# Prologue rescheduling across ACT, PE and DVE: split layer-norm moments, a deferred K residue part, early key-block matmul, clock-warming matmuls and activation-table preloads

A Trainium2 kernel in raw Bass, reviewed for correctness before it was run.

## The reference

~~~python
import numpy as np
import jax
import jax.numpy as jnp
def _softmax(x, axis=-1):
    return jax.nn.softmax(x, axis=axis)
def _gelu(x):
    return jax.nn.gelu(x, approximate=True)
def _silu(x):
    return jax.nn.silu(x)
def _sigmoid(x):
    return jax.nn.sigmoid(x)
def _layernorm(x, axis=-1, eps=1e-05):
    m = jnp.mean(x, axis=axis, keepdims=True)
    v = jnp.var(x, axis=axis, keepdims=True)
    return (x - m) / jnp.sqrt(v + eps)
def _scatter_add(tgt, idx, src, axis=0):
    return tgt.at[idx].add(src)
def _segment_sum(src, seg, n):
    return jax.ops.segment_sum(src, seg, n)
kernel_name = 'mk_prb_d1_jaxref_r8_a6d265'
def setup_inputs(seed: int=0):
    np.random.seed(seed)
    _w = jnp.asarray
    def _L0_attn_setup():
        import jax, jax.numpy as jnp
        import numpy as np
        DIM = 128
        HEADS = 16
        DIM_HEAD = DIM // HEADS
        LATENT = DIM // 4
        SCALE = DIM_HEAD ** (-0.5)
        key = jax.random.key(seed)
        ks = jax.random.split(key, 8)
        B, S = (2, 256)
        init = lambda k, shape, fan_in: jax.random.normal(k, shape, jnp.float32) * fan_in ** (-0.5)
        return {'x': jax.random.normal(ks[0], (B, S, DIM), jnp.float32), 'Wq': init(ks[1], (DIM, DIM), DIM), 'bq': jnp.zeros((DIM,), jnp.float32), 'Wl': init(ks[2], (DIM, LATENT), DIM), 'bl': jnp.zeros((LATENT,), jnp.float32), 'Wk': init(ks[3], (LATENT, DIM), LATENT), 'bk': jnp.zeros((DIM,), jnp.float32), 'Wv': init(ks[4], (LATENT, DIM), LATENT), 'bv': jnp.zeros((DIM,), jnp.float32), 'Wo': init(ks[5], (DIM, DIM), DIM), 'bo': jnp.zeros((DIM,), jnp.float32)}
    _L0_attn_in = _L0_attn_setup()
    def _L0_ffn_setup():
        import jax, jax.numpy as jnp
        import numpy as np
        H = 8
        QD = 32
        HALF = QD // 2
        DIMS = (32, 32)
        TOPK = 16
        DTK = 4
        EPS_BN = 1e-05
        EPS_NORM = 1e-12
        def _l2norm(x):
            n = jnp.linalg.norm(x, axis=-1, keepdims=True)
            return x / jnp.maximum(n, EPS_NORM)
        key = jax.random.key(seed)
        ks = jax.random.split(key, 6)
        B, S, D, O, E = (2, 64, 128, 128, 128)
        hidden_states = jax.random.normal(ks[0], (B, S, D), jnp.float32)
        Wq = jax.random.normal(ks[1], (D, H * QD), jnp.float32) * 0.02
        bq = jnp.zeros((H * QD,), jnp.float32)
        bn_gamma = jnp.ones((QD,), jnp.float32)
        bn_beta = jnp.zeros((QD,), jnp.float32)
        sub_key0 = jax.random.normal(ks[2], (DIMS[0], HALF), jnp.float32) * 0.02
        sub_key1 = jax.random.normal(ks[3], (DIMS[1], HALF), jnp.float32) * 0.02
        expert_down = jax.random.normal(ks[4], (E, D), jnp.float32) * 0.02
        expert_up = jax.random.normal(ks[5], (E, O), jnp.float32) * 0.02
        return {'hidden_states': hidden_states, 'Wq': Wq, 'bq': bq, 'bn_gamma': bn_gamma, 'bn_beta': bn_beta, 'sub_key0': sub_key0, 'sub_key1': sub_key1, 'expert_down': expert_down, 'expert_up': expert_up}
    _L0_ffn_in = _L0_ffn_setup()
    _d = {'L0_attn_x': _L0_attn_in['x'], 'L0_attn_Wq': _L0_attn_in['Wq'], 'L0_attn_bq': _L0_attn_in['bq'], 'L0_attn_Wl': _L0_attn_in['Wl'], 'L0_attn_bl': _L0_attn_in['bl'], 'L0_attn_Wk': _L0_attn_in['Wk'], 'L0_attn_bk': _L0_attn_in['bk'], 'L0_attn_Wv': _L0_attn_in['Wv'], 'L0_attn_bv': _L0_attn_in['bv'], 'L0_attn_Wo': _L0_attn_in['Wo'], 'L0_attn_bo': _L0_attn_in['bo'], 'L0_ffn_Wq': _L0_ffn_in['Wq'], 'L0_ffn_bq': _L0_ffn_in['bq'], 'L0_ffn_bn_gamma': _L0_ffn_in['bn_gamma'], 'L0_ffn_bn_beta': _L0_ffn_in['bn_beta'], 'L0_ffn_sub_key0': _L0_ffn_in['sub_key0'], 'L0_ffn_sub_key1': _L0_ffn_in['sub_key1'], 'L0_ffn_expert_down': _L0_ffn_in['expert_down'], 'L0_ffn_expert_up': _L0_ffn_in['expert_up']}
    _x0 = _d['L0_attn_x']
    _d['L0_attn_x'] = jax.random.normal(jax.random.fold_in(jax.random.key(seed), 1), (16, 256, 128), dtype=_x0.dtype)
    del _x0
    return _d
def reference(L0_attn_x, L0_attn_Wq, L0_attn_bq, L0_attn_Wl, L0_attn_bl, L0_attn_Wk, L0_attn_bk, L0_attn_Wv, L0_attn_bv, L0_attn_Wo, L0_attn_bo, L0_ffn_Wq, L0_ffn_bq, L0_ffn_bn_gamma, L0_ffn_bn_beta, L0_ffn_sub_key0, L0_ffn_sub_key1, L0_ffn_expert_down, L0_ffn_expert_up):
    def _L0_attn_ref(x, Wq, bq, Wl, bl, Wk, bk, Wv, bv, Wo, bo):
        import jax, jax.numpy as jnp
        import numpy as np
        DIM = 128
        HEADS = 16
        DIM_HEAD = DIM // HEADS
        LATENT = DIM // 4
        SCALE = DIM_HEAD ** (-0.5)
        B, S, D = x.shape
        H, Dh = (HEADS, DIM_HEAD)
        q = (x @ Wq + bq).reshape(B, S, H, Dh)
        latent = x @ Wl + bl
        k = (latent @ Wk + bk).reshape(B, S, H, Dh)
        v = (latent @ Wv + bv).reshape(B, S, H, Dh)
        scores = jnp.einsum('bihd,bjhd->bhij', q, k) * SCALE
        attn = jax.nn.softmax(scores, axis=-1)
        out = jnp.einsum('bhij,bjhd->bihd', attn, v).reshape(B, S, D)
        out = out @ Wo + bo
        return out
    def _L0_ffn_ref(hidden_states, Wq, bq, bn_gamma, bn_beta, sub_key0, sub_key1, expert_down, expert_up):
        import jax, jax.numpy as jnp
        import numpy as np
        H = 8
        QD = 32
        HALF = QD // 2
        DIMS = (32, 32)
        TOPK = 16
        DTK = 4
        EPS_BN = 1e-05
        EPS_NORM = 1e-12
        def _l2norm(x):
            n = jnp.linalg.norm(x, axis=-1, keepdims=True)
            return x / jnp.maximum(n, EPS_NORM)
        B, S, D = hidden_states.shape
        q = (hidden_states @ Wq + bq).reshape(B, S, H, QD)
        mean = q.mean(axis=(0, 1, 2))
        var = q.var(axis=(0, 1, 2))
        q = (q - mean) / jnp.sqrt(var + EPS_BN) * bn_gamma + bn_beta
        q0 = _l2norm(q[..., :HALF])
        q1 = _l2norm(q[..., HALF:])
        k0 = _l2norm(sub_key0)
        k1 = _l2norm(sub_key1)
        s0 = jnp.einsum('bshq,kq->bshk', q0, k0)
        s1 = jnp.einsum('bshq,kq->bshk', q1, k1)
        ts0, ti0 = jax.lax.top_k(s0, DTK)
        ts1, ti1 = jax.lax.top_k(s1, DTK)
        comb_s = (ts0[..., :, None] + ts1[..., None, :]).reshape(B, S, H, DTK * DTK)
        comb_i = (ti0[..., :, None] * DIMS[1] + ti1[..., None, :]).reshape(B, S, H, DTK * DTK)
        top_s, pos = jax.lax.top_k(comb_s, TOPK)
        idx = jnp.take_along_axis(comb_i, pos, axis=-1)
        w = jax.nn.softmax(top_s, axis=-1)
        down = expert_down[idx]
        up = expert_up[idx]
        eh = jnp.einsum('bshkd,bsd->bshk', down, hidden_states)
        eh = jax.nn.gelu(eh, approximate=False)
        out = jnp.einsum('bshko,bshk->bso', up, eh * w)
        return out
    x = L0_attn_x
    xn = _layernorm(x, axis=-1)
    x = x + _L0_attn_ref(xn, L0_attn_Wq, L0_attn_bq, L0_attn_Wl, L0_attn_bl, L0_attn_Wk, L0_attn_bk, L0_attn_Wv, L0_attn_bv, L0_attn_Wo, L0_attn_bo) + _L0_ffn_ref(xn, L0_ffn_Wq, L0_ffn_bq, L0_ffn_bn_gamma, L0_ffn_bn_beta, L0_ffn_sub_key0, L0_ffn_sub_key1, L0_ffn_expert_down, L0_ffn_expert_up)
    return x
_drawn_inputs = setup_inputs
def setup_inputs(seed=0):
    import zlib
    import numpy as np
    out = dict(_drawn_inputs(seed))
    spreads = {'L0_attn_bq': (0.0, 0.492),
     'L0_attn_bl': (0.0, 0.1),
     'L0_attn_bk': (0.0, 0.8),
     'L0_attn_bv': (0.0, 0.1),
     'L0_attn_bo': (0.0, 0.1),
     'L0_ffn_bq': (0.0, 0.8),
     'L0_ffn_bn_gamma': (1.0, 0.6),
     'L0_ffn_bn_beta': (0.0, 0.8)}
    factors = {'L0_ffn_Wq': 8.0,
     'L0_ffn_sub_key0': 8.0,
     'L0_ffn_sub_key1': 8.0,
     'L0_ffn_expert_down': 3.389,
     'L0_ffn_expert_up': 3.475}
    for name, (base, spread) in spreads.items():
        noise = np.random.default_rng([zlib.crc32(name.encode()), seed]).standard_normal(out[name].shape)
        drawn = base * np.exp(spread * noise) if base else spread * noise
        out[name] = jnp.asarray(drawn.astype(out[name].dtype))
    for name, factor in factors.items():
        out[name] = (out[name] * factor).astype(out[name].dtype)
    return out
~~~

## The kernel before

This version passed the check below.

Parts that the change does not touch are left out, as marked.

~~~python
from contextlib import ExitStack
import numpy as np
import concourse.bass as bass
from concourse import mybir
F32 = mybir.dt.float32
BF16 = mybir.dt.bfloat16
ALU = mybir.AluOpType
ACT = mybir.ActivationFunctionType
AX = mybir.AxisListType.X
P = 128
NEG = -1.0e20
C_ID, C_AVG, C_GRP = 0, 128, 256
C_ONE = C_GRP + 248
C_END = C_ONE + 32
def constants():
    c = np.zeros((P, C_END), np.float32)
    p = np.arange(P)
    c[p, C_ID + p] = 1.0
    c[:, C_AVG:C_AVG + P] = (p[:, None] % 32 == p[None, :] % 32) / 8.0
    c[p, C_GRP + 120 + p // 16] = 1.0
    c[:, C_ONE:C_END] = np.array([0x3F803F80], np.uint32).view(np.float32)
    return c
def program(nc, x, Wq, bq, Wl, bl, Wk, bk, Wv, bv, Wo, bo,
            fWq, fbq, gamma, beta, key0, key1, down, up, const, scratch, out):
    B, S, D = x.shape
    T = B * S
    NT = T // P
    CH = 512
    NC = T // CH
    TC = CH // P
    BT = S // P
    L = Wl.shape[1]
    H, DH = 16, 8
    NPAIR = H // 2
    SCALE = float(DH) ** -0.5
    VC = DH + 1
    VT = 2 * H * VC
    FH, FQ = 8, 32
    G = 2 * FH
    NK = 32
    TOP = 4
    KP = NK + TOP
    E = down.shape[0]
    TERMS = 6
    ROWS = TERMS * DH
    PARTS = 3
    RUNS = (((0, 0, 3), (3, 0, 1), (4, 0, 2)),
            ((0, 0, 2), (2, 0, 3), (5, 0, 1)))
    RING = 4
    LAG = 11
    LN_EPS, BN_EPS, NORM_EPS = 1e-5, 1e-5, 1e-12
# ... lines 52 to 54 left out
    with ctx:
        def sb(name, shape, dt=F32):
            return ctx.enter_context(nc.sbuf_tensor(name, shape, dt))
        def sem(name):
            return ctx.enter_context(nc.semaphore(name))
        cst = sb("cst", [P, C_END])
        ident = cst[:, C_ID:C_ID + P]
        ident_b = ident.bitcast(BF16).rearrange("p (n a) -> p n a", a=2)[:, :, 1]
        avg = cst[:, C_AVG:C_AVG + P]
        grp = cst[:, C_GRP + 120:C_GRP + 128]
        wq_sb = sb("wq_sb", [P, D]); wl_sb = sb("wl_sb", [P, L]); wkv_in = sb("wkv_in", [L, 2, D])
        wlT = sb("wlT", [L, P]); wkv = sb("wkv", [P, 2, D])
# ... lines 67 to 75 left out
        keys_n = sb("keys_n", [NK, 2, 3])
        keys_rep = sb("keys_rep", [NK, 4, 2, 16])
        kblk = sb("kblk", [P, 8, NK])
        x_sb = sb("x_sb", [P, NT, D])
        xnT = sb("xnT", [P, T])
        gT = xnT
        st6 = sb("st6", [P, NT, 6]); mv = sb("mv", [P, NT, 2])
        ve = sb("ve", [P, NT]); sd = sb("sd", [P, NT]); rs = sb('rs', [P, NT])
        nm = ve
        eps = sb("eps", [P, 1])
        vhat = sb("vhat", [P, VC + NT * VT])
        parts = sb("parts", [P, 2, 2, 3, CH], BF16)
        fst = sb("fst", [P, 2, NC, 6]); fmv = sb("fmv", [P, 2, 2])
        bnv = sb("bnv", [P, 16])
        fqT = sb("fqT", [P, 2, T])
        rn_t = sb("rn_t", [P, CH]); rn = sb("rn", [P, NT, G])
        QS = sb("QS", [P, RING, NPAIR, S], BF16)
        KS = sb("KS", [P, RING, NPAIR, S], BF16)
        negm = sb("negm", [P, 2, BT, 2, NPAIR])
        mpart = sb("mpart", [P, BT, 2, 2, NPAIR], BF16)
        mT = sb("mT", [2 * H, S], BF16)
        Eb = sb("Eb", [P, 4, 2 * BT * S])
        xn_sb = Eb[:, 0, :].rearrange("p (a t d) -> p a t d", a=2, t=TC)
        sq = [Eb[:, 1 - i, :].rearrange("p (r n) -> p r n", r=2) for i in range(2)]
        q32 = Eb[:, 2, :].rearrange("p (r n) -> p r n", r=2)
        r32 = Eb[:, 3, :].rearrange("p (r n) -> p r n", r=2)
# ... lines 102 to 105 left out
        NH = BT * FH
        s_sb = sb("s_sb", [P, NH, 2, KP]); r_sb = sb("r_sb", [P, NH, KP])
        top8 = sb("top8", [P, NH, 2, 8]); top4 = sb("top4", [P, NH, 8])
        ZW = NK + 3 * TOP
# ... lines 110 to 119 left out
        SI = [ctx.enter_context(nc.psum_tensor(f"SI{i}", [P, 1024], F32)) for i in range(2)]
        SJ = ctx.enter_context(nc.psum_tensor("SJ", [P, 1024], F32))
        bank = [ctx.enter_context(nc.psum_tensor(f"bank{i}", [P, 512], F32)) for i in range(2)]
        psO, psM = bank[0][:, :], bank[1][:, :]
        psX = [psO, SI[1][:, 512:1024]]
        def value_bank(c):
            return psV if c < NC - 1 else psX[0]
        psQ, psK, psV = SJ[:, 0:512], SJ[:, 512:1024], SI[1][:, 0:512]
        psW = psQ
        psF = [SI[0][:, 0:512], SI[0][:, 512:1024], psM]
        psN = [psO[:, 0:P], psM[:, 0:P], psO[:, 2 * P:3 * P], psO[:, 3 * P:4 * P]]
        psB = psM
        psG = [SJ[:, 0:512], SJ[:, 512:1024]]
        psH = [psM, psO]
        psS = [SI[0][:, 0:512], SI[0][:, 512:1024]]
        psT, psC, psP = SI[0][:, 0:S], SI[1][:, 0:512], SI[0][:, 512:512 + S]
        psY = SJ[:, :].rearrange("p (t z) -> p t z", t=2)[:, :, 0:D]
        FILTER = 2
        REPLACED = (0, 4, 10, 12, 16)
        HEADS = [4 * q + 2 * e + u for e in range(2) for q in range(NH // 4) for u in range(2)]
# ... lines 140 to 143 left out
        names = (
            "w0 w w2 zeros eps stats aggr std rstd nm xn xT xnT vzero vzero2 vone kone pad pad2 "
            "wl wl_ev wkv wkv_ev q q_ev k k_ev v v_ev f f_ev f_st "
            "hi_q hi_k r_q r_k mid_q mid_k lo_q lo_k spill0 spill1 "
            "kn1 kn2 kn3 kn4 kn5 krep kmm kblk dT downT "
            "ba bb bc bd bn dve_step "
            "ff sq n2 n2c n2r n2s rnT rn g g_ev "
            "si mx mh ms mt mt_ev mrow "
# ... lines 152 to 158 left out
        VSPLIT = 5
        def v_tiles(c0, c1):
            return vhat[:, VC + c0 * TC * VT:VC + c1 * TC * VT].rearrange("p (n v) -> p n v", v=2 * VC)
        block = ctx.enter_context(nc.Block())
        NSLOT = NPAIR * B
        N0 = NSLOT - LAG
        LB = B - 1
# ... lines 166 to 169 left out
        def four(v):
            return col(v).unsqueeze(0).to_broadcast([4, FQ, 1])
        W0LOADS = [(cst[:, :], const), (wl_sb[:, :], Wl), (wkv_in[:, 0, :], Wk), (wkv_in[:, 1, :], Wv),
                   (vecs[0:L, 6:7], col(bl))]
        WLOADS = [(fwq_sb[:, :], fWq), (wq_sb[:, :], Wq), (vecs[:, 0:1], col(bq)), (vecs[:, 1:2], col(bk)),
# ... lines 175 to 180 left out
        NSPILL = 2 * PARTS
        NLOAD = 2 * sum(len(runs) for runs in RUNS)
        @block.sync
        def _(sp):
            for c in range(NC):
                sp.dma_start(x_sb[:, TC * c:TC * (c + 1), :], xt[:, TC * c:TC * (c + 1), :]).then_inc(s_x[c], 16)
                if c == 0:
                    for dst, src in W0LOADS:
# ... lines 189 to 244 left out
        def _(act):
            A = nc.scalar.activation
            def first_part(c, t):
# ... lines 248 to 251 left out
                A(parts[:, c % 2, t, 0, :], q32[:, t, :], ACT.Copy).then_inc(s["hi_" + nm], 1)
            def second_part(c, t):
                nm = "qk"[t]
                act.wait_ge(s["r_" + nm], c + 1)
# ... lines 256 to 260 left out
            def deviations(c):
                act.wait_ge(s["aggr"], c + 1)
                if c == 0:
                    act.wait_ge(s["eps"], 1)
                A(sd[:, TC * c:TC * (c + 1)], mv[:, TC * c:TC * (c + 1), 1], ACT.Sqrt, bias=eps[:, :]).then_inc(s["std"], 1)
            def normalise(c):
                act.wait_ge(s["nm"], c + 1)
                if c >= 2:
                    act.wait_ge(s["xT"], c - 1)
                for t in range(TC):
                    n = TC * c + t
                    last = A(xn_sb[:, c % 2, t, :], x_sb[:, n, :], ACT.Identity, bias=nm[:, n:n + 1], scale=rs[:, n:n + 1])
                last.then_inc(s["xn"], 1)
# ... lines 274 to 280 left out
            A(vecs[:, 8:9], psW[:, 2 * D:2 * D + 1], ACT.Identity, bias=vecs[:, 1:2])
            A(vecs[:, 9:10], psW[:, 2 * D + 1:2 * D + 2], ACT.Identity, bias=vecs[:, 7:8]).then_inc(s["wkv_ev"], 1)
            deviations(1)
            for c in range(NC - 1):
                normalise(c + 1)
                first_part(c, 0)
                first_part(c, 1)
                features(c, 0)
                features(c, 1)
                if c + 2 < NC:
                    deviations(c + 2)
                second_part(c, 0)
                second_part(c, 1)
                if c == 4:
                    act.wait_ge(s["kn2"], 1)
                    A(keys_n[:, :, 1], keys_n[:, :, 0], ACT.Sqrt).then_inc(s["kn3"], 1)
            act.wait_ge(s["dT"], 1)
            A(downT[:, :], psX[0][:, 0:E], ACT.Copy).then_inc(s["downT"], 1)
            features(NC - 1, 0)
            features(NC - 1, 1)
            first_part(NC - 1, 0)
            act.wait_ge(s["bc"], 1)
            A(bnv[:, 6:7], bnv[:, 5:6], ACT.Sqrt).then_inc(s["bd"], 1)
            first_part(NC - 1, 1)
            def filter_scores(to, e, src):
                A(half(to[:, :, :, 0:NK], e).rearrange("p q u a k -> p q (u a) k"),
                  src.rearrange("p (q g k) -> p q g k", g=4, k=NK), ACT.Copy).then_inc(s["fs_ev"], 1)
            def best_four(b, e):
                act.wait_ge(s["t8"], 2 * b + e + 1)
                if b >= 1:
                    act.wait_ge(s["mr"], 4 * b)
                A(half(top4[:, :, 0:TOP], e), half(top8[:, :, 1, 0:TOP], e), ACT.Copy).then_inc(s["t4"], 1)
            for slot in range(NSLOT):
                k = slot % 8
                if FILTER <= slot < FILTER + NC:
                    c = slot - FILTER
                    if c == 0:
                        act.wait_ge(s["bn"], 1)
                        act.wait_ge(s["xT"], NC)
                    if c >= 2:
                        act.wait_ge(s["n2"], c - 1)
                    A(sq[c % 2], fqT[:, :, c * CH:(c + 1) * CH], ACT.Square,
                      bias=bnv[:, 8:9], scale=bnv[:, 7:8]).then_inc(s["sq"], 1)
                    if c == 2:
                        second_part(NC - 1, 0)
                        second_part(NC - 1, 1)
                    act.wait_ge(s["g"], c + 1)
                    A(gT[:, c * CH:(c + 1) * CH], psG[c % 2], ACT.Gelu).then_inc(s["g_ev"], 1)
                b = slot // 8 - 1
                if b == 0 and k in (2, 3):
                    act.wait_ge(s["fs"], k - 1)
                    act.wait_ge(s["pad"], 1)
                    filter_scores(s_sb, k - 2, psM)
                if k == 2 and 1 <= b < B:
                    act.wait_ge(s["fs"], 2 * b + 2)
                    act.wait_ge(s["mr"], 4 * b)
                    act.wait_ge(s["sel"], b)
                    for e in range(2):
                        filter_scores(s_sb, e, psH[e])
                m = slot - LAG - 6
                if m >= 0 and m % 4 == 0 and m // 4 < 2 * B:
                    q = m // 4
                    act.wait_ge(s["pv"], 2 * q + 2)
                    if q >= 2:
                        act.wait_ge(s["ct"], q // 2)
                    A(Osb[:, q % 2, :], psO[:, (q % 2) * S:(q % 2 + 1) * S], ACT.Copy).then_inc(s["o_ev"], 1)
                bw = (slot - LAG - 10) // 8
                if k == 5 and 0 <= bw < B:
                    act.wait_ge(s["wt"], 2 * (bw + 1))
                    if bw >= 1:
                        act.wait_ge(s["y"], bw)
                    A(wgT[:, :], psM[:, 0:S], ACT.Copy).then_inc(s["wt_ev"], 1)
                ba = (slot - LAG - 12) // 8
                if k == 7 and 0 <= ba < B:
                    act.wait_ge(s["onp"], ba + 1)
                    if ba >= 1:
                        act.wait_ge(s["y"], ba)
                    A(onT[:, :], psM[:, 0:S], ACT.Identity, bias=vecs[:, 9:10]).then_inc(s["onT"], 1)
                by = (slot - LAG - 13) // 8
                if k == 0 and 0 <= by < B:
                    act.wait_ge(s["y"], by + 1)
                    if by >= 2:
                        act.wait_ge(s[f"st{by % 2}"], 16 * (by // 2))
                    A(ysb[:, by % 2, :, :].rearrange("p t d -> p (t d)"), psM[:, 0:S], ACT.Copy).then_inc(s["y_ev"], 1)
                n = slot - LAG
                if 0 <= n < NPAIR * B:
# ... lines 367 to 369 left out
                    elif n == 0:
                        act.wait_ge(s["lo_q"], NC)
                        act.wait_ge(s["lo_k"], NC)
                        act.wait_ge(s["n2"], NC)
                    A(Eb[:, n % 4, :], SJ[:, :], ACT.Exp).then_inc(s["ex"], 1)
                if k in (3, 4) and 0 <= b < B:
                    best_four(b, k - 3)
                if k == 5 and 0 <= bw < B:
                    act.wait_ge(s["ct"], bw + 1)
                    if bw >= 1:
                        act.wait_ge(s["on"], bw)
                    A(heads, psM.rearrange("p (c r) -> p c r", r=32)[:, :, 0:2 * VC].rearrange("p c (u v) -> p c u v", u=2),
                      ACT.Copy).then_inc(s["ct_ev"], 1)
                if k == 0 and 0 <= b < B:
                    act.wait_ge(s["mt"], b + 1)
                    if b >= 1:
                        act.wait_ge(s["mrow"], 32 * b)
                    A(mT[:, :], psM[0:2 * H, 0:S], ACT.Copy).then_inc(s["mt_ev"], 1)
                if k == 6 and slot < NPAIR * B:
                    fb = fqT[:, :, slot // 8 * S:(slot // 8 + 1) * S]
                    A(fb, fb, ACT.Identity, bias=bnv[:, 8:9], scale=bnv[:, 7:8]).then_inc(s["ff"], 1)
                if slot == FILTER + NC:
                    act.wait_ge(s["n2r"], NC // 2)
                    A(rn_t[:, :], rn_t[:, :], ACT.Sqrt).then_inc(s["n2s"], 1)
                if k == 5 and 0 <= b < B:
                    act.wait_ge(s["z"], b + 1)
                    A(z_sb[:, :, :], z_sb[:, :, :], ACT.Exp).then_inc(s["ze"], 1)
            def weights(n):
                act.wait_ge(s["sj"], n + 1)
                act.wait_ge(s["pv"], (n - 4) // 2 + 1)
                A(Eb[:, n % 4, :], second(n)[:, :], ACT.Exp).then_inc(s["ex"], 1)
            def last_scores(e):
                act.wait_ge(s["fs"], 2 * LB + 2)
                filter_scores(s_last, e, psS[e])
            def outputs(q):
                act.wait_ge(s["pv"], 2 * q + 2)
                act.wait_ge(s["ct"], q // 2)
                A(Osb[:, q % 2, :], psO[:, (q % 2) * S:(q % 2 + 1) * S], ACT.Copy).then_inc(s["o_ev"], 1)
            def heads_turned(b, src, dst):
                act.wait_ge(s["onp"], b + 1)
# ... lines 410 to 412 left out
            def finished(b, src):
                act.wait_ge(s["y"], b + 1)
                act.wait_ge(s[f"st{b % 2}"], 16 * (b // 2))
                A(ysb[:, b % 2, :, :], src, ACT.Copy).then_inc(s["y_ev" if b < LB - 1 else "last_fin"], 1)
            in_bank = psM[:, 0:S].rearrange("p (t d) -> p t d", d=D)
            finished(LB - 2, in_bank)
            act.wait_ge(s["pad2"], 1)
            last_scores(0)
            act.wait_ge(s["mt"], B)
            act.wait_ge(s["mrow"], 32 * LB)
            A(mT[:, :], psM[0:2 * H, 0:S], ACT.Copy).then_inc(s["mt_ev"], 1)
            weights(N0)
            last_scores(1)
# ... lines 426 to 431 left out
            act.wait_ge(s["z"], B)
            A(z_sb[:, :, :], z_sb[:, :, :], ACT.Exp).then_inc(s["ze"], 1)
            for n in range(N0 + 6, N0 + 9):
                weights(n)
            outputs(2 * LB)
            weights(N0 + 9)
            heads_turned(LB - 1, psM[:, 0:S], onT)
            weights(N0 + 10)
            outputs(2 * LB + 1)
# ... lines 441 to 444 left out
        def _(pe):
            mm = nc.tensor.matmul
            turn = nc.tensor.transpose
            def project_qk(c):
                xc = xnT[:, c * CH:(c + 1) * CH]
                pe.wait_ge(s["xnT"], c + 1)
                if c >= 1:
                    pe.wait_ge(s["q_ev"], c)
                mm(psQ, wq_sb[:, :], xc, start=True, stop=True).then_inc(s["q"], 1)
                if c >= 1:
                    pe.wait_ge(s["k_ev"], c)
                mm(psK, wkv[:, 0, :], xc, start=True, stop=True).then_inc(s["k"], 1)
            def project_f(c):
                for r in range(2):
                    i = 2 * c + r
                    if i >= 3:
                        pe.wait_ge(s["f_ev"], i - 2)
                    mm(psF[i % 3], fwq_sb[:, r * P:(r + 1) * P], xnT[:, c * CH:(c + 1) * CH],
                       start=True, stop=True).then_inc(s["f"], 1)
            def project_v(c):
                xc = xnT[:, c * CH:(c + 1) * CH]
                if c == NC - 1:
                    pe.wait_ge(s["downT"], 1)
                elif c >= 1:
                    pe.wait_ge(s["v_ev"], c)
                for t in range(TC):
                    last = mm(value_bank(c)[:, t * P:(t + 1) * P], xc[:, t * P:(t + 1) * P], wkv[:, 1, :], start=True, stop=True)
                last.then_inc(s["v"], 1)
            def turn_x(c):
# ... lines 474 to 478 left out
                last.then_inc(s["xT"], 1)
            def keep_warm(n, bank):
                for _ in range(n):
                    mm(bank, zeros, zeros.unsqueeze(1).to_broadcast([P, 4, P]), start=True, stop=True)
            pe.wait_ge(s["zeros"], 1)
            keep_warm(10, psF[0])
            pe.wait_ge(s["w0"], NW0)
            mm(psW[0:L, 0:P], wl_sb[:, :], ident, start=True, stop=True).then_inc(s["wl"], 1)
            pe.wait_ge(s["wl_ev"], 1)
            mm(psW[:, 0:2 * D], wlT[:, :], wkv_in[:, :, :].rearrange("p a d -> p (a d)"), start=True, stop=True)
# ... lines 489 to 512 left out
            pe.wait_ge(s["w2"], NW2)
            mm(psX[0][:, 0:E], down_sb[:, :], ident, start=True, stop=True).then_inc(s["dT"], 1)
            pe.wait_ge(s["xnT"], NC)
            project_f(NC - 1)
# ... lines 517 to 519 left out
            pe.wait_ge(s["q_ev"], NC)
            mm(psG[0], downT[:, :], xnT[:, 0:CH], start=True, stop=True).then_inc(s["g"], 1)
            bn_variance()
            def si(n):
# ... lines 524 to 528 left out
                elif n == 1:
                    pe.wait_ge(s["v_ev"], NC - 1)
                else:
                    pe.wait_ge(s["mx"], n - 1)
# ... lines 533 to 538 left out
            def norms(c):
                pe.wait_ge(s["sq"], c + 1)
                if c == 0:
                    pe.wait_ge(s["v_ev"], NC)
                elif c == 2:
                    pe.wait_ge(s["kblk"], 1)
# ... lines 545 to 553 left out
            def sj(n):
# ... lines 555 to 568 left out
                for t in range(BT):
                    for e in range(2):
                        r = slice(64 * e, 64 * e + ROWS + 2)
                        last = mm(second(n)[:, (e * BT + t) * S:(e * BT + t + 1) * S],
                                  KS[r, b % RING, pr, t * P:(t + 1) * P],
                                  QS[r, b % RING, pr, :], start=True, stop=True)
                last.then_inc(s["sj"], 1)
            def values(g):
# ... lines 577 to 579 left out
                if g == 0:
                    pe.wait_ge(s["rn"], 1)
                    pe.wait_ge(s["v_ev"], NC)
                elif q >= 1 and u == 0:
                    pe.wait_ge(s["o_ev"], q)
                for t in range(BT):
                    for c in range(4):
                        h = 8 * (q % 2) + 2 * c + u
                        v0 = VC + (BT * b + t) * VT + 2 * VC * h - VC * u
                        e0 = ((c % 2) * BT + t) * S
                        last = mm(psO[32 * c:32 * c + 2 * VC, (q % 2) * S:(q % 2 + 1) * S], vhat[:, v0:v0 + 2 * VC],
                                  Eb[:, (2 * g + c // 2) % 4, e0:e0 + S], start=(u + t == 0), stop=(u + t == BT),
                                  tile_position=(0, 32 * c), skip_group_check=True)
                last.then_inc(s["pv"], 1)
            def turn_maxima(b):
# ... lines 595 to 597 left out
                for t in range(BT):
                    last = mm(psM[0:2 * H, t * P:(t + 1) * P], mpart[:, t, :, :, :].rearrange("p e a r -> p (e a r)"),
                              ident_b, start=True, stop=True)
                last.then_inc(s["mt"], 1)
            def scores(b, halves, dst):
                for q in range(2 * BT):
                    t, r = q // 2, q % 2
                    tok = (BT * b + t) * P
                    for e in halves:
                        rows = slice(64 * e, 64 * (e + 1))
                        last = mm(dst[e][:, q * P:(q + 1) * P], fqT[rows, r, tok:tok + P],
                                  kblk[rows, 4 * e:4 * (e + 1), :].rearrange("p g k -> p (g k)"), start=True, stop=True)
                last.then_inc(s["fs"], len(halves))
            def turn_products(t, dst):
                for h in range(FH):
                    last = mm(dst[:, t * P:(t + 1) * P], prod[:, t, h, :, :].rearrange("p i j -> p (i j)"), ident,
                              start=(h == 0), stop=(h == FH - 1), is_transpose=True)
                last.then_inc(s["wt"], 1)
            def turn_outputs(b, dst):
# ... lines 617 to 630 left out
            def finish(b):
                pe.wait_ge(s["onT"], b + 1)
                pe.wait_ge(s["wg"], b + 1)
                for t in range(BT):
                    mm(psM[:, t * D:(t + 1) * D], onT[:, t * P:(t + 1) * P], wo_sb[:, :], start=True, stop=False)
                    last = mm(psM[:, t * D:(t + 1) * D], wgT[:, t * P:(t + 1) * P], up_sb[:, :], start=False, stop=(b < LB - 1))
                    if b == LB - 1:
                        last = mm(psM[:, t * D:(t + 1) * D], ident, x_sb[:, BT * b + t, :], start=False, stop=True)
                last.then_inc(s["y"], 1)
            si(0)
            for slot in range(NSLOT):
                k = slot % 8
                if slot == FILTER + NC + 1:
                    pe.wait_ge(s["n2s"], 1)
                    for t in range(NC // 2):
                        last = turn(psO[:, t * P:(t + 1) * P], rn_t[:, t * P:(t + 1) * P], ident)
                    last.then_inc(s["rnT"], 1)
                if LAG + 1 <= slot <= LAG + 3:
                    if slot == LAG + 1:
                        pe.wait_ge(s["rn"], 1)
                    keep_warm(4, psO)
                n = slot - LAG
                if n >= 0:
                    sj(n)
                b = (slot - LAG - 12) // 8
                if k == 7 and 0 <= b < B:
                    turn_heads(b, psM)
                m = slot - LAG - 3
                if m >= 0 and m % 2 == 0 and k != 2:
# ... lines 660 to 662 left out
                if m >= 0 and k == 2:
                    pe.wait_ge(s["fs_ev"], 2 * (slot // 8))
                    values(m // 2)
                if FILTER <= slot < FILTER + NC:
                    norms(slot - FILTER)
                c = slot + 1 if slot == 0 else slot
                if slot != 1 and c < NC:
                    if c >= 2:
                        pe.wait_ge(s["g_ev"], c - 1)
                    else:
                        pe.wait_ge(s["k_ev"], NC)
                    mm(psG[c % 2], downT[:, :], xnT[:, c * CH:(c + 1) * CH], start=True, stop=True).then_inc(s["g"], 1)
                if slot == 2:
                    pe.wait_ge(s["bn"], 1)
                    pe.wait_ge(s["krep"], 1)
                    mm(psM[:, 0:NK], keys_rep[:, :, :, :].rearrange("k h a d -> k (h a d)"), cst[0:NK, 0:NK],
                       start=True, stop=True).then_inc(s["kmm"], 1)
                b = slot // 8 - 1
                if k == 0 and 0 <= b < B:
                    turn_maxima(b)
                if b == 0 and k in (1, 2):
                    if k == 1:
                        pe.wait_ge(s["kblk"], 1)
                        pe.wait_ge(s["mt_ev"], 1)
                        pe.wait_ge(s["ff"], 1)
                    else:
                        pe.wait_ge(s["fs_ev"], 1)
                    scores(0, (k - 1,), [psM, psM])
                if k == 1 and 1 <= b < B:
                    pe.wait_ge(s["mt_ev"], b + 1)
# ... lines 693 to 696 left out
                if k in (3, 4) and 0 <= b < B:
                    t = k - 3
                    pe.wait_ge(s["pr"], 4 * b + 2 * t + 2)
                    if t == 0:
                        pe.wait_ge(s["fs_ev"], 2 * (b + 2))
                    turn_products(t, psM)
                b = (slot - LAG - 10) // 8
                if k == 5 and 0 <= b < B:
                    turn_outputs(b, psM)
                b = (slot - LAG - 12) // 8
                if k == 7 and 0 <= b < B:
# ... lines 708 to 719 left out
            pe.wait_ge(s["pr"], 4 * LB - 2)
            turn_products(0, psM)
            sj(N0 + 4)
            sj(N0 + 5)
            values(4 * LB - 1)
            pe.wait_ge(s["pr"], 4 * LB)
            turn_products(1, psM)
            sj(N0 + 6)
            turn_outputs(LB - 1, psM)
            values(4 * LB)
            sj(N0 + 7)
            sj(N0 + 8)
            values(4 * LB + 1)
            sj(N0 + 9)
            turn_heads(LB - 1, psM)
            sj(N0 + 10)
            values(4 * LB + 2)
# ... lines 737 to 745 left out
            for t in range(BT):
                mm(psY[:, t, :], wgT_last[:, t * P:(t + 1) * P], up_sb[:, :], start=True, stop=False)
                mm(psY[:, t, :], ident, x_sb[:, BT * LB + t, :], start=False, stop=False)
            turn_heads(LB, psP)
            finish(LB - 1)
            pe.wait_ge(s["onT"], B)
            for t in range(BT):
                last = mm(psY[:, t, :], onT_last[:, t * P:(t + 1) * P], wo_sb[:, :], start=False, stop=True)
            last.then_inc(s["y"], 1)
        @block.vector
        def _(dve):
            V = nc.vector
            step = [0]
            V.memset(onT[:, 0:P // 2], 0.0).then_inc(s["zeros"], 1)
            V.memset(eps[:, :], LN_EPS).then_inc(s["eps"], 1)
            V.memset(vhat[:, VC + VSPLIT * TC * VT:], 0.0).then_inc(s["vzero2"], 1)
            dve.wait_ge(s["vzero2"], 1)
            V.memset(v_tiles(VSPLIT, NC)[:, :, DH:VC], 1.0).then_inc(s["vone"], 1)
# ... lines 764 to 775 left out
            def k_ev(c):
# ... lines 777 to 780 left out
                V.tensor_scalar(q32[:, 1, :], psK, vecs[:, 8:9], None, ALU.add).then_inc(s["k_ev"], 1)
            def v_rows(c):
                dve.wait_ge(s["v"], c + 1)
                if c == 0:
                    dve.wait_ge(s["vone"], 2)
                V.tensor_copy(v_tiles(c, c + 1)[:, :, 0:DH], value_bank(c).rearrange("p (n v) -> p n v", v=DH)).then_inc(s["v_ev"], 1)
            def moments(c):
                dve.wait_ge(s_x[c], 16)
                tiles = range(TC * c, TC * (c + 1))
                for n in tiles:
                    last = V.bn_stats(st6[:, n, :], x_sb[:, n, :])
                last.then_inc(s["stats"], 1)
                dve.wait_ge(s["stats"], c + 1)
                for n in tiles:
                    last = V.bn_aggr(mv[:, n, :], st6[:, n, :])
                last.then_inc(s["aggr"], 1)
            def scales(c):
                dve.wait_ge(s["std"], c + 1)
                V.reciprocal(rs[:, TC * c:TC * (c + 1)], sd[:, TC * c:TC * (c + 1)]).then_inc(s["rstd"], 1)
                dve.wait_ge(s["rstd"], c + 1)
                V.scalar_tensor_tensor(nm[:, TC * c:TC * (c + 1)], mv[:, TC * c:TC * (c + 1), 0], -1.0,
                                       rs[:, TC * c:TC * (c + 1)], ALU.mult, ALU.mult).then_inc(s["nm"], 1)
            def x_rows(c):
                dve.wait_ge(s["xT"], c + 1)
                V.tensor_copy(xnT[:, c * CH:(c + 1) * CH], psX[c % 2]).then_inc(s["xnT"], 1)
            def feature_moments(c):
                for r in range(2):
                    dve.wait_ge(s["f_ev"], 2 * c + r + 1)
                    V.bn_stats(fst[:, r, c, :], fqT[:, r, c * CH:(c + 1) * CH]).then_inc(s["f_st"], 1)
            moments(0)
            scales(0)
            moments(1)
            x_rows(0)
            scales(1)
            def bn_shift():
                dve.wait_ge(s["ba"], 2)
                chain(V.tensor_copy(bnv[:, 4:5], psB[:, 0:1]))
                chain(V.tensor_scalar(bnv[:, 10:12], fmv[:, :, 0], bnv[:, 4:5], None, ALU.subtract))
                chain(V.tensor_tensor(bnv[:, 12:14], bnv[:, 10:12], bnv[:, 10:12], ALU.mult))
                V.tensor_tensor(bnv[:, 2:4], bnv[:, 12:14], fmv[:, :, 1], ALU.add).then_inc(s["bb"], 1)
            def bn_deviation():
                dve.wait_ge(s["bb"], 2)
                V.tensor_scalar(bnv[:, 5:6], psB[:, 2:3], BN_EPS, None, ALU.add).then_inc(s["bc"], 1)
            def bn_scale():
                dve.wait_ge(s["w2"], NW2)
                V.tensor_scalar(bnv[:, 10:11], bnv[:, 4:5], -1.0, None, ALU.mult)
                dve.wait_ge(s["bd"], 1)
                chain(V.reciprocal(bnv[:, 14:15], bnv[:, 6:7]))
                chain(V.tensor_tensor(bnv[:, 7:8], bnv[:, 14:15], vecs[:, 2:3], ALU.mult))
                V.tensor_scalar(bnv[:, 8:9], bnv[:, 10:11], bnv[:, 7:8], vecs[:, 3:4], ALU.mult, ALU.add).then_inc(s["bn"], 1)
            for c in range(NC - 1):
                if c >= 1:
                    feature_moments(c - 1)
                q_ev(c)
                k_ev(c)
                if c + 2 < NC:
                    moments(c + 2)
                x_rows(c + 1)
                if c + 2 < NC:
                    scales(c + 2)
                v_rows(c)
                if c == 3:
                    dve.wait_ge(s["kn1"], 1)
                    V.tensor_reduce(keys_n[:, :, 0], keys_sq[:, :, :], axis=AX, op=ALU.add).then_inc(s["kn2"], 1)
                if c == 5:
                    dve.wait_ge(s["kn4"], 1)
                    V.reciprocal(keys_n[:, :, 0], keys_n[:, :, 2]).then_inc(s["kn5"], 1)
            feature_moments(NC - 2)
            feature_moments(NC - 1)
            dve.wait_ge(s["f_st"], 2 * NC)
            for r in range(2):
                last = V.bn_aggr(fmv[:, r, :], fst[:, r, :, :])
            last.then_inc(s["ba"], 1)
# ... lines 854 to 856 left out
            bn_deviation()
            v_rows(NC - 1)
            bn_scale()
            def inverse_squares(i):
# ... lines 861 to 865 left out
            for slot in range(NSLOT):
                k = slot % 8
                b = slot // 8 - 1
                if slot < NPAIR * B:
                    bb, pr = slot // NPAIR, slot % NPAIR
                    if pr == 0 and bb >= 2:
                        dve.wait_ge(s["ms"], bb - 1)
                    dve.wait_ge(s["si"], slot + 1)
                    V.tensor_reduce(negm[:, bb % 2, :, :, pr].rearrange("p t e -> p e t"),
                                    SI[slot % 2][:, :].rearrange("p (e t j) -> p e t j", e=2, j=S),
                                    axis=AX, op=ALU.max, negate=True).then_inc(s["mx"], 1)
                b = slot // 8 - 1
                if slot == 3:
                    dve.wait_ge(s["kmm"], 1)
                    V.tensor_tensor(kblk[:, :, :], psM[:, 0:NK].unsqueeze(1).to_broadcast([P, 8, NK]),
                                    grp.unsqueeze(2).to_broadcast([P, 8, NK]), ALU.mult).then_inc(s["kblk"], 1)
                if FILTER + 2 <= slot <= FILTER + NC and slot % 2 == 0:
                    inverse_squares((slot - FILTER - 2) // 2)
                if slot == FILTER + NC + 1:
                    dve.wait_ge(s["rnT"], 1)
                    for i in range(NC // 2):
                        last = V.tensor_copy(rn[:, 2 * TC * i:2 * TC * (i + 1), :].rearrange("p (c t) g -> p t c g", t=TC),
                                             psO[:, i * P:(i + 1) * P].rearrange("p (t c g) -> p t c g", t=TC, g=G))
                    last.then_inc(s["rn"], 1)
                if k in (2, 3) and 0 <= b < B:
# ... lines 891 to 1010 left out
        def _(pool):
            V = nc.gpsimd
            TT = V.tensor_tensor
            V.memset(vhat[:, 0:VC + VSPLIT * TC * VT], 0.0).then_inc(s["vzero"], 1)
            pool.wait_ge(s["vzero"], 1)
            V.memset(v_tiles(0, VSPLIT)[:, :, DH:VC], 1.0).then_inc(s["vone"], 1)
# ... lines 1017 to 1022 left out
            def residues(c):
                if c == NC - 1:
                    pool.wait_ge(s["bn"], 1)
                for t, nm in enumerate(("q", "k")):
                    pool.wait_ge(s["hi_" + nm], c + 1)
# ... lines 1028 to 1040 left out
            for c in range(NC):
# ... lines 1042 to 1048 left out
                if c == 6:
                    pool.wait_ge(s["kn5"], 1)
                    for h in range(4):
                        last = TT(keys_rep[:, h, :, :], keys[:, :, :],
                                  keys_n[:, :, 0:1].to_broadcast([NK, 2, 16]), ALU.mult)
                    last.then_inc(s["krep"], 1)
            def gated(b):
                pool.wait_ge(s["wt_ev"], b + 1)
# ... lines 1057 to 1207 left out
NAMES = ["L0_attn_x", "L0_attn_Wq", "L0_attn_bq", "L0_attn_Wl", "L0_attn_bl", "L0_attn_Wk", "L0_attn_bk",
         "L0_attn_Wv", "L0_attn_bv", "L0_attn_Wo", "L0_attn_bo", "L0_ffn_Wq", "L0_ffn_bq", "L0_ffn_bn_gamma",
         "L0_ffn_bn_beta", "L0_ffn_sub_key0", "L0_ffn_sub_key1", "L0_ffn_expert_down", "L0_ffn_expert_up"]
BY_HEAD = ("L0_attn_Wq", "L0_attn_bq", "L0_attn_Wk", "L0_attn_bk")
def head_order(a):
    return a.reshape(-1, 2, 2, 2, 2, 8).transpose(0, 3, 1, 4, 2, 5).reshape(a.shape)
def kernel(**inputs):
# ... lines 1215 to 1218 left out
    for name in NAMES:
# ... lines 1220 to 1222 left out
        args.append(nc.dram_tensor(name, a.shape, mybir.dt.from_np(a.dtype), kind="ExternalInput").ap())
    arrays["const"] = constants()
    args.append(nc.dram_tensor("const", (P, C_END), F32, kind="ExternalInput").ap())
    shape = inputs["L0_attn_x"].shape
    args.append(nc.dram_tensor("qk_parts", (2, shape[0] // 2, 16, 3, 8, 512), BF16, kind="Internal").ap())
    args.append(nc.dram_tensor("out", shape, F32, kind="ExternalOutput").ap())
# ... lines 1229 to 1231 left out
~~~

## The change

The change shortens the stretch between the projection loop and the first attention slots. DVE issues `bn_stats` separately from `bn_aggr` and evacuates V before computing the next scales. ACT defers one K residue conversion past the last feature copies. PE runs the `kmm` matmul for the block-diagonal keys in slot 1 and runs zero matmuls so its clock stays up. Two one-column activations into an unused `bnv` column aim to bring in the Sqrt and Exp tables before they are needed.

~~~diff
--- before.py
+++ after.py
@@ -85,9 +85,9 @@
         eps = sb("eps", [P, 1])
         vhat = sb("vhat", [P, VC + NT * VT])
         parts = sb("parts", [P, 2, 2, 3, CH], BF16)
         fst = sb("fst", [P, 2, NC, 6]); fmv = sb("fmv", [P, 2, 2])
-        bnv = sb("bnv", [P, 16])
+        bnv = sb("bnv", [P, 16]); spare = bnv[:, 15:16]
         fqT = sb("fqT", [P, 2, T])
         rn_t = sb("rn_t", [P, CH]); rn = sb("rn", [P, NT, G])
         QS = sb("QS", [P, RING, NPAIR, S], BF16)
         KS = sb("KS", [P, RING, NPAIR, S], BF16)
@@ -289,16 +289,18 @@
                 features(c, 1)
                 if c + 2 < NC:
                     deviations(c + 2)
                 second_part(c, 0)
-                second_part(c, 1)
+                if c < NC - 2:
+                    second_part(c, 1)
                 if c == 4:
                     act.wait_ge(s["kn2"], 1)
                     A(keys_n[:, :, 1], keys_n[:, :, 0], ACT.Sqrt).then_inc(s["kn3"], 1)
             act.wait_ge(s["dT"], 1)
             A(downT[:, :], psX[0][:, 0:E], ACT.Copy).then_inc(s["downT"], 1)
             features(NC - 1, 0)
             features(NC - 1, 1)
+            second_part(NC - 2, 1)
             first_part(NC - 1, 0)
             act.wait_ge(s["bc"], 1)
             A(bnv[:, 6:7], bnv[:, 5:6], ACT.Sqrt).then_inc(s["bd"], 1)
             first_part(NC - 1, 1)
@@ -325,8 +327,10 @@
                         second_part(NC - 1, 0)
                         second_part(NC - 1, 1)
                     act.wait_ge(s["g"], c + 1)
                     A(gT[:, c * CH:(c + 1) * CH], psG[c % 2], ACT.Gelu).then_inc(s["g_ev"], 1)
+                    if c == NC - 1:
+                        A(spare, bnv[:, 6:7], ACT.Sqrt)
                 b = slot // 8 - 1
                 if b == 0 and k in (2, 3):
                     act.wait_ge(s["fs"], k - 1)
                     act.wait_ge(s["pad"], 1)
@@ -390,8 +394,9 @@
                     A(fb, fb, ACT.Identity, bias=bnv[:, 8:9], scale=bnv[:, 7:8]).then_inc(s["ff"], 1)
                 if slot == FILTER + NC:
                     act.wait_ge(s["n2r"], NC // 2)
                     A(rn_t[:, :], rn_t[:, :], ACT.Sqrt).then_inc(s["n2s"], 1)
+                    A(spare, bnv[:, 8:9], ACT.Exp)
                 if k == 5 and 0 <= b < B:
                     act.wait_ge(s["z"], b + 1)
                     A(z_sb[:, :, :], z_sb[:, :, :], ACT.Exp).then_inc(s["ze"], 1)
             def weights(n):
@@ -639,8 +644,16 @@
                 last.then_inc(s["y"], 1)
             si(0)
             for slot in range(NSLOT):
                 k = slot % 8
+                if slot == 1:
+                    pe.wait_ge(s["bc"], 1)
+                    pe.wait_ge(s["krep"], 1)
+                    mm(psM[:, 0:NK], keys_rep[:, :, :, :].rearrange("k h a d -> k (h a d)"), cst[0:NK, 0:NK],
+                       start=True, stop=True).then_inc(s["kmm"], 1)
+                    pe.wait_ge(s["v_ev"], NC)
+                if slot in (1, 2):
+                    keep_warm(3, psO)
                 if slot == FILTER + NC + 1:
                     pe.wait_ge(s["n2s"], 1)
                     for t in range(NC // 2):
                         last = turn(psO[:, t * P:(t + 1) * P], rn_t[:, t * P:(t + 1) * P], ident)
@@ -671,13 +684,8 @@
                         pe.wait_ge(s["g_ev"], c - 1)
                     else:
                         pe.wait_ge(s["k_ev"], NC)
                     mm(psG[c % 2], downT[:, :], xnT[:, c * CH:(c + 1) * CH], start=True, stop=True).then_inc(s["g"], 1)
-                if slot == 2:
-                    pe.wait_ge(s["bn"], 1)
-                    pe.wait_ge(s["krep"], 1)
-                    mm(psM[:, 0:NK], keys_rep[:, :, :, :].rearrange("k h a d -> k (h a d)"), cst[0:NK, 0:NK],
-                       start=True, stop=True).then_inc(s["kmm"], 1)
                 b = slot // 8 - 1
                 if k == 0 and 0 <= b < B:
                     turn_maxima(b)
                 if b == 0 and k in (1, 2):
@@ -789,10 +797,11 @@
                 tiles = range(TC * c, TC * (c + 1))
                 for n in tiles:
                     last = V.bn_stats(st6[:, n, :], x_sb[:, n, :])
                 last.then_inc(s["stats"], 1)
+            def spreads(c):
                 dve.wait_ge(s["stats"], c + 1)
-                for n in tiles:
+                for n in range(TC * c, TC * (c + 1)):
                     last = V.bn_aggr(mv[:, n, :], st6[:, n, :])
                 last.then_inc(s["aggr"], 1)
             def scales(c):
                 dve.wait_ge(s["std"], c + 1)
@@ -807,12 +816,15 @@
                 for r in range(2):
                     dve.wait_ge(s["f_ev"], 2 * c + r + 1)
                     V.bn_stats(fst[:, r, c, :], fqT[:, r, c * CH:(c + 1) * CH]).then_inc(s["f_st"], 1)
             moments(0)
+            spreads(0)
             scales(0)
             moments(1)
+            spreads(1)
             x_rows(0)
             scales(1)
+            moments(2)
             def bn_shift():
                 dve.wait_ge(s["ba"], 2)
                 chain(V.tensor_copy(bnv[:, 4:5], psB[:, 0:1]))
                 chain(V.tensor_scalar(bnv[:, 10:12], fmv[:, :, 0], bnv[:, 4:5], None, ALU.subtract))
@@ -832,14 +844,16 @@
                 if c >= 1:
                     feature_moments(c - 1)
                 q_ev(c)
                 k_ev(c)
-                if c + 2 < NC:
+                if 1 <= c < NC - 2:
                     moments(c + 2)
                 x_rows(c + 1)
                 if c + 2 < NC:
+                    spreads(c + 2)
+                v_rows(c)
+                if c + 2 < NC:
                     scales(c + 2)
-                v_rows(c)
                 if c == 3:
                     dve.wait_ge(s["kn1"], 1)
                     V.tensor_reduce(keys_n[:, :, 0], keys_sq[:, :, :], axis=AX, op=ALU.add).then_inc(s["kn2"], 1)
                 if c == 5:
@@ -874,9 +888,9 @@
                     V.tensor_reduce(negm[:, bb % 2, :, :, pr].rearrange("p t e -> p e t"),
                                     SI[slot % 2][:, :].rearrange("p (e t j) -> p e t j", e=2, j=S),
                                     axis=AX, op=ALU.max, negate=True).then_inc(s["mx"], 1)
                 b = slot // 8 - 1
-                if slot == 3:
+                if slot == 1:
                     dve.wait_ge(s["kmm"], 1)
                     V.tensor_tensor(kblk[:, :, :], psM[:, 0:NK].unsqueeze(1).to_broadcast([P, 8, NK]),
                                     grp.unsqueeze(2).to_broadcast([P, 8, NK]), ALU.mult).then_inc(s["kblk"], 1)
                 if FILTER + 2 <= slot <= FILTER + NC and slot % 2 == 0:
~~~

## The check

The check is the build for the chip, then a run in the instruction-level simulator with its race detector on. The run must end, and the outputs must be finite and agree with the reference within bounds. The ways it can end:

A. it passes
B. a data race: two accesses to the same memory (SBUF, PSUM or DRAM) that nothing orders, a PSUM bank conflict among them
C. a semaphore race: a wait that different increments can meet, or an increment or clear that is not ordered with a wait and can change what the wait sees
D. deadlock or hang: instructions wait on each other for ever, whether the build finds the cycle, the simulator stops, or the run times out
E. NaN or inf turns up in an output or on the way
F. wrong values: finite, but they differ from the reference by more than the check allows
G. a read of memory that was never written or still holds another tile's data, or an access out of bounds
H. the build refuses the kernel: no space, an operand or instruction that the hardware rules do not allow, or a check of the builder such as low-precision accumulation
I. the chip stops the program with an error

## The review, before the run

**Spare column (least trusted).** `A(spare, bnv[:, 6:7], ACT.Sqrt)` runs in slot 9 (c = NC-1 = 7, FILTER = 2). `A(spare, bnv[:, 8:9], ACT.Exp)` runs in slot 10. Both write `bnv[:, 15:16]`.
- No semaphore orders the pair. ACT's slot-10 waits are `fs` >= 1, `pad` >= 1 and `n2r` >= 4. They lead back to `mt_ev`, `ff` and `sq`, all issued before the slot-9 Sqrt.
- Only ACT's in-order queue separates the two writes. The same file waits between two memsets of one region (`dve.wait_ge(s["vzero2"], 1)`), so a strict detector could object.
- The kernel also counts on in-order completion: the `bnv[:, 10:11]` write in `bn_scale` has no increment of its own and is covered by later `chain` steps. Nothing shown reads column 15.
- The inputs are ordered and finite. Column 6 passes through `bd` and then `bn`, column 8 through `bn`, and ACT waits on `bn` in slot 2.

**`psM` and the early `kmm`.** The wait changes from `bn` to `bc`.
- `psB` is `psM`. Its last DVE read is `psB[:, 2:3]` in `bn_deviation`, the instruction that increments `bc`. `psB[:, 0:1]` is read earlier on the same engine.
- Feature pass i = 14 also uses `psM` (14 % 3 = 2). ACT's read raises `f_ev`, and `feature_moments(7)` waits for 16 before `ba`, so `bc` implies it.
- DVE reads `kmm` in slot 1 and raises `kblk`. The `kblk` wait in `norms` at c == 2 protects the bank afterwards.
- `keys_rep` is covered by the `krep` wait.

**`psO` warm matmuls.** `pe.wait_ge(s["v_ev"], NC)` covers the last reader, `v_rows(7)` from `value_bank(7)`. The earlier `downT` read is covered by `project_v(7)`. Slot 2's trio stands above `norms(0)`, so it cannot clear an open norm group; slot 3 has none. `zeros` lives in `onT`, which is rewritten only much later; the existing warm calls at LAG+1 already rely on that.

**Deadlock: slot 1.** DVE waits for `kmm`; PE waits for `bc`, `krep` and `v_ev` = 8. DVE produces `bc` and all `v_ev` increments before its slot loop. Pool produces `krep` at c = 6, before `residues(7)` waits for `bn`. No cycle appears.

**Deadlock: deferred `second_part(6, 1)`.** Pool's `lo_k` for chunk 6 now follows `features(7, 1)`. That needs `f` = 16 from `project_f(7)`, which needs `xnT` = 8 and older `f_ev` values. None of these needs `mid_k` = 7. Every chunk still runs once and in order: 0 to 5 in the loop, 6 after it, 7 in slot 4.

**Moments and spreads.** `moments` runs for 0, 1 and 2, then c+2 for c = 1..5, giving 3..7. `spreads` runs for 0 and 1, then 2..7. Each `spreads(c)` waits for `stats` >= c+1 after exactly c+1 increments. `st6` and `mv` slices are distinct per tile.

**`v_rows(c)` before `scales(c + 2)`.** ACT normalises c+1 in trip c, from scales of the previous DVE trip. PE's `project_v(c)` should need only chunk c, `v_ev` = c and at most `turn_x(c + 1)`. A cycle would need PE to turn chunk c+2 before `project_v(c)`. That loop is hidden, but ACT's one-chunk lookahead argues against it.

**Dropped `bn` wait on PE.** Later consumers still get it through ACT: `norms` by `sq`, `scores` by `ff`. `norms(0)` keeps its own `v_ev` wait.

**Numerics and operands.** The real arithmetic is the same; only order changed. Warm matmuls write zeros that are overwritten with `start=True`. Shapes and dtypes match forms already in use.

Chances: A 0.74, B 0.14, C 0.02, D 0.06, E 0.01, F 0.01, G 0.01, H 0.01, I 0.00.

Forecast: A

## The result

The version failed with a data race.

~~~text
RaceCondition: Single-core race (core 0)
WRITE(bnv) without proper synchronization with prior op WRITE(bnv) which is Activation instruction #114, but this WRITE is only synchronized with Activation instructions through #112.
Prior Instruction I-723 : ACT Activation out=[dt.float32@bnv_set+15:[[16, 128], [1, 1]]] in=[dt.float32@bnv_set+6:[[16, 128], [1, 1]], 0, 1, 0] func=ActivationFunctionType.Sqrt 
Current Instruction I-729 : ACT Activation out=[dt.float32@bnv_set+15:[[16, 128], [1, 1]]] in=[dt.float32@bnv_set+8:[[16, 128], [1, 1]], 0, 1, 0] func=ActivationFunctionType.Exp 
~~~

## The repair

A later version passed the same check. Against the failing version:

~~~diff
--- before.py
+++ after.py
@@ -80,19 +80,19 @@
         xnT = sb("xnT", [P, T])
         gT = xnT
         st6 = sb("st6", [P, NT, 6]); mv = sb("mv", [P, NT, 2])
         ve = sb("ve", [P, NT]); sd = sb("sd", [P, NT]); rs = sb('rs', [P, NT])
         nm = ve
         eps = sb("eps", [P, 1])
         vhat = sb("vhat", [P, VC + NT * VT])
         parts = sb("parts", [P, 2, 2, 3, CH], BF16)
         fst = sb("fst", [P, 2, NC, 6]); fmv = sb("fmv", [P, 2, 2])
-        bnv = sb("bnv", [P, 16]); spare = bnv[:, 15:16]
+        bnv = sb("bnv", [P, 16]); spare, spare2 = bnv[:, 15:16], bnv[:, 9:10]
         fqT = sb("fqT", [P, 2, T])
         rn_t = sb("rn_t", [P, CH]); rn = sb("rn", [P, NT, G])
         QS = sb("QS", [P, RING, NPAIR, S], BF16)
         KS = sb("KS", [P, RING, NPAIR, S], BF16)
         negm = sb("negm", [P, 2, BT, 2, NPAIR])
         mpart = sb("mpart", [P, BT, 2, 2, NPAIR], BF16)
         mT = sb("mT", [2 * H, S], BF16)
         Eb = sb("Eb", [P, 4, 2 * BT * S])
         xn_sb = Eb[:, 0, :].rearrange("p (a t d) -> p a t d", a=2, t=TC)
@@ -389,19 +389,19 @@
                     if b >= 1:
                         act.wait_ge(s["mrow"], 32 * b)
                     A(mT[:, :], psM[0:2 * H, 0:S], ACT.Copy).then_inc(s["mt_ev"], 1)
                 if k == 6 and slot < NPAIR * B:
                     fb = fqT[:, :, slot // 8 * S:(slot // 8 + 1) * S]
                     A(fb, fb, ACT.Identity, bias=bnv[:, 8:9], scale=bnv[:, 7:8]).then_inc(s["ff"], 1)
                 if slot == FILTER + NC:
                     act.wait_ge(s["n2r"], NC // 2)
                     A(rn_t[:, :], rn_t[:, :], ACT.Sqrt).then_inc(s["n2s"], 1)
-                    A(spare, bnv[:, 8:9], ACT.Exp)
+                    A(spare2, bnv[:, 8:9], ACT.Exp)
                 if k == 5 and 0 <= b < B:
                     act.wait_ge(s["z"], b + 1)
                     A(z_sb[:, :, :], z_sb[:, :, :], ACT.Exp).then_inc(s["ze"], 1)
             def weights(n):
                 act.wait_ge(s["sj"], n + 1)
                 act.wait_ge(s["pv"], (n - 4) // 2 + 1)
                 A(Eb[:, n % 4, :], second(n)[:, :], ACT.Exp).then_inc(s["ex"], 1)
             def last_scores(e):
                 act.wait_ge(s["fs"], 2 * LB + 2)
~~~

## Which parts matter

Each of these was run through the same check:

- only the part of the repair at lines 89 to 89 (from `bnv = sb("bnv", [P, 16]); spare = bnv[:, 15:16]`) of the failing version: failed with a data race, as before

## Why

**The fault.** Two activations on ACT write the same column, and no semaphore lies between them. The change names that column with `spare = bnv[:, 15:16]`, then adds `A(spare, bnv[:, 6:7], ACT.Sqrt)` and `A(spare, bnv[:, 8:9], ACT.Exp)`. Neither carries a `then_inc`.

With T = 4096 and CH = 512, NC is 8. FILTER is 2, so the Sqrt under `if c == NC - 1:` runs in slot 9, and the Exp under `if slot == FILTER + NC:` runs in slot 10.

**Order on ACT.**
- Slot 9: Square for c = 7 (raises `sq`), Gelu (raises `g_ev`), Sqrt into column 15.
- Slot 10: waits on `fs` and `pad`, one `filter_scores` Copy (raises `fs_ev`), wait on `n2r`, Sqrt of `rn_t` (raises `n2s`), Exp into column 15.

This gives five instructions between the two writes, which fits I-723 and I-729 in the message.

**Why "only ... through #112".** Read from the message and the passing code, a compute instruction counts as finished for the checker if a wait leads back to it or to the increment of a later compute instruction of the same engine. Before the Exp, ACT's newest wait is `act.wait_ge(s["n2r"], NC // 2)`. Since `norms(7)` waits for `sq` = 8, this reaches back to the Square of c = 7.

If only activations are numbered, Square, Gelu and Sqrt as #112, #113 and #114 fit the message, which names #112 and #114. The body of `inverse_squares` is left out, so the step from `n2r` back to `norms(7)` is read from the names and the fit; the slot-10 wait on `fs` reaches the same Square in printed lines, since PE issues `norms(7)` before the first half of `scores` in slot 9.

The first increment after the Sqrt is `fs_ev`, from the slot-10 Copy. PE waits for it before the second half of `scores`. ACT sees the resulting `fs` = 2 only in slot 11, one slot after the Exp.

**The repair.** It has two lines. One defines `spare2` as `bnv[:, 9:10]`; the other makes the Exp write `spare2`. The two writes then touch different columns. No shown line uses column 9 of `bnv` otherwise.

The definition alone was run and failed with the data race as before, so the redirected Exp is what removes it. The definition only supplies the name. The Exp line alone was not run; the name `spare2` would be undefined.

The repair adds no ordering. It removes the overlap, and with it the pair the detector objects to. That is a real removal of the conflict, not a masking of it, since the two writes no longer share any bytes; neither column is read in any shown line.

Two other candidate cures were not run: a `then_inc` on the Sqrt with an ACT wait before the Exp, or moving the Exp behind the slot-11 `fs` wait.

**Not involved.** The repair leaves the `moments`/`spreads` split, the deferred `second_part(NC - 2, 1)`, the early `kmm` and the added `keep_warm` calls untouched, and the repaired version passes with them. Whether the two dummy activations achieve the intended table preloads is not settled by these runs.

## On a chip

Harm to the outputs is unlikely: no shown line reads column 15, so either write may land last. This rests on the code; the Trainium skill's VectorE: DVE Perf Modes page reports stale same-engine read-after-write without a semaphore, but nothing shown measures two ScalarE writes to one address.

## The review in hindsight

The review found the exact pair and the exact reason. It wrote "No semaphore orders the pair" and traced the slot-10 waits back to instructions "all issued before the slot-9 Sqrt". It then gave B only 0.14 and forecast A.

The step that went wrong is the comfort drawn from "The kernel also counts on in-order completion". In `bn_scale`, the `bnv[:, 10:11]` write has no increment of its own, but the review itself says it is "covered by later `chain` steps". In-order completion there lets a later increment vouch for an earlier instruction, provided that something waits on that increment. Before the Exp, ACT waits on nothing that follows the Sqrt, so the comparison does not hold.

"Nothing shown reads column 15" bears on wrong values, not on a write-after-write race.

The better precedent was also in the review: `dve.wait_ge(s["vzero2"], 1)` between two Vector memsets of one region. That line shows the kernel paying for a wait between overlapping writes of one engine. With it, the trace already made pointed to B.

## What to carry to other kernels

When dummy instructions are added for their side effect, such as table preloads, treat their outputs as real writes: this race detector flagged two overlapping writes on one engine although both sat in program order. For each such write, look at the waits before the next overlapping access and ask which instruction of the engine they prove finished. Giving each dummy its own scratch column cleared the check here; merely declaring the second column did not.
